# A change to a kernel

A Trainium2 kernel in raw Bass. Each change is traced through the code before it is run; then its result is given, and at the end why.

## The inputs

From the reference program:

~~~python
kernel_name = 'mk_sandwich_d1_jaxref_r4_669de5'
~~~

The reference program's inputs, by name, type and shape:

~~~text
L0_attn_x: float32 [1, 4096, 256]
L0_attn_w_qkv: float32 [256, 768]
L0_attn_b_qkv: float32 [768]
L0_attn_w_proj: float32 [256, 256]
L0_attn_b_proj: float32 [256]
L0_ffn_q_proj_w: float32 [128, 256]
L0_ffn_router_w: float32 [48, 128]
L0_ffn_aux_keys: float32 [1024, 128]
L0_ffn_aux_values: float32 [1024, 256]
L0_ffn_reliability_mask: float32 [1024]
L0_ffn_unc_w1: float32 [64, 256]
L0_ffn_unc_b1: float32 [64]
L0_ffn_unc_w2: float32 [1, 64]
L0_ffn_unc_b2: float32 [1]
L0_ffn_gate_w1: float32 []
L0_ffn_gate_bias: float32 []
~~~

## The kernel

This version passes the check below. Parts that the changes do not touch are left out, as marked.

~~~python
from contextlib import ExitStack
import concourse.bass as bass
from concourse import mybir
F32 = mybir.dt.float32
BF16 = mybir.dt.bfloat16
ALU = mybir.AluOpType
ACT = mybir.ActivationFunctionType
AX = mybir.AxisListType
P = 128
CH = 512
EPS = 1e-5
NB = 3
# ... lines 13 to 15 left out
def sandwich_kernel(nc, x, w_qkv, b_qkv, w_proj, b_proj, q_proj_w, router_w, aux_keys, aux_values,
                    reliability_mask, unc_w1, unc_b1, unc_w2, unc_b2, gate_w1, gate_bias, out):
    _, T, C = x.shape
    H = 16
    D = C // H
    NT = T // P
    NC = T // CH
    TPC = CH // P
    CC = C // P
    BOT = q_proj_w.shape[0]
    RD = router_w.shape[0]
    N = aux_keys.shape[0]
    NV = N // P
    F1 = unc_w1.shape[0]
    SCALE = float(D) ** -0.5
    RSQ = float(RD) ** -0.5
    ROWS = 6 * D
    MROWS = 3
    KG = NT // 4
    AHEAD = 2
    ITS = H * NC
    MASKROW = 64
    assert ROWS == 96 and C == 256 and T == 4096 and BOT == P and RD <= MASKROW and N == 1024
    x_t = x[0].rearrange("(t p) c -> p t c", p=P)
    out_t = out[0].rearrange("(t p) c -> p t c", p=P)
    parts_dram = nc.dram_tensor("qk_parts", (2, 3, C, T), BF16, kind="Internal").ap()
    with ExitStack() as ctx:
        def sb(name, shape, dt=F32):
            return ctx.enter_context(nc.sbuf_tensor(name, shape, dt))
        def sem(name):
            return ctx.enter_context(nc.semaphore(name))
        ps = ctx.enter_context(nc.psum_tensor("ps", [P, 8, CH], F32))
        x_sb = sb("x_sb", [P, NT, C])
        v_all = sb("v_all", [P, NT * C])
        attn = sb("attn", [P, NC * TPC * C + 4 * D])
        work = sb("work", [P, 8192])
        q_raw = sb("q_raw", [P, NB * T // 2])
        k_raw = sb("k_raw", [P, NB * T // 2])
        v_head = sb("v_head", [P, NB, NT, 32])
        o_sb = sb("o_sb", [P, CH])
        ident = sb("ident", [P, P])
        ident_bf = sb("ident_bf", [P, P], BF16)
        sel = sb("sel", [P, D + 1])
        stats = sb("stats", [P, NT, 6])
        mv = sb("mv", [P, NT, 2])
        rstd = sb("rstd", [P, NT])
        veps = sb("veps", [P, NT])
        hvar = sb("hvar", [P, NT])
# ... lines 64 to 69 left out
        q_stack = q_raw[:, :].bitcast(BF16).rearrange("p (b t) -> p b t", b=NB)
        k_stack = k_raw[:, :].bitcast(BF16).rearrange("p (b t) -> p b t", b=NB)
        v_rows = v_all[:, :].rearrange("p (t c) -> p t c", c=C)
        xn = work[:, 0:1024].rearrange("p (t c) -> p t c", t=TPC)
        xnT = work[:, 1024:2048].rearrange("p (k t) -> p k t", k=CC)
        wqkv = work[:, 2048:3584].rearrange("p (k n) -> p k n", k=CC)
        qk_f32 = work[:, 3584:4608].rearrange("p (b t) -> p b t", b=2)
        qk_rest = work[:, 4608:5632].rearrange("p (b t) -> p b t", b=2)
        qk_part = work[:, 5632:7168].bitcast(BF16).rearrange("p (b r t) -> p b r t", b=2, r=3)
# ... lines 79 to 98 stand in the diff
        keys = k_raw[:, 3072:4096].rearrange("p (v c) -> p v c", v=NV)
        keysT = k_raw[:, 4096:5120]
        rkT = k_raw[:, 5120:6144]
        qpw = q_raw[:, 0:256]
        qpT = q_raw[:, 256:512].rearrange("p (k n) -> p k n", k=CC)
        routw = q_raw[:, 512:640]
        routT = q_raw[:, 640:640 + RD]
        u1w = q_raw[:, 704:960]
        u1T = q_raw[:, 960:1088].rearrange("p (k n) -> p k n", k=CC)
        small = q_raw[:, 1088:1152]
        u1b, u2w, u2b, gw, gb = (small[:, i:i + 1] for i in range(5))
        lvs, lvm, lvr = (small[:, i:i + 1] for i in range(5, 8))
        ones = q_raw[:, 1152:1280]
        top8 = q_raw[:, 1440:1472].rearrange("p (i e) -> p i e", i=TPC)
        nbias = q_raw[:, 1280:1284]
        wsum = q_raw[:, 1284:1288]
        wrec = q_raw[:, 1288:1292]
        lv = q_raw[:, 1312:1344]
        learned = q_raw[:, 1344:1376]
        gate = q_raw[:, 1376:1408]
        gtmp = q_raw[:, 1408:1440]
# ... lines 120 to 126 stand in the diff
        consts = sem("consts")
        st_done = sem("st_done")
        rstd_done = sem("rstd_done")
        pool_own = sem("pool_own")
        xn_ready = sem("xn_ready")
# ... lines 132 to 142 left out
        exp_done = sem("exp_done")
        m_ready = sem("m_ready")
        max_used = sem("max_used")
        negmax_ready = sem("negmax_ready")
        nmparts_ready = sem("nmparts_ready")
        vhead_ready = sem("vhead_ready")
        pv_done = sem("pv_done")
        o_evac = sem("o_evac")
        comb_ready = sem("comb_ready")
        rinv_done = sem("rinv_done")
        comb_used = sem("comb_used")
        mrow_ready = sem("mrow_ready")
        mrow_done = sem("mrow_done")
        dve_passed = sem("dve_passed")
        pool_passed = sem("pool_passed")
        pe_passed = sem("pe_passed")
        w3_in = sem("w3_in")
        w3_init = sem("w3_init")
# ... lines 161 to 167 stand in the diff
        y_own = sem("y_own")
        y_evac = sem("y_evac")
        var_ready = sem("var_ready")
        rs_ready = sem("rs_ready")
        h_ready = sem("h_ready")
        hT_psum = sem("hT_psum")
        hT_ready = sem("hT_ready")
        qy_psum = sem("qy_psum")
        qy_ready = sem("qy_ready")
        rq_psum = sem("rq_psum")
        rq_ready = sem("rq_ready")
        u_psum = sem("u_psum")
        u_ready = sem("u_ready")
        l_psum = sem("l_psum")
        l_ready = sem("l_ready")
# ... lines 183 to 185 left out
        picked_ready = sem("picked_ready")
        e_ready = sem("e_ready")
        w_sum = sem("w_sum")
        wr_ready = sem("wr_ready")
        wT_psum = sem("wT_psum")
        wT_ready = sem("wT_ready")
        agg_psum = sem("agg_psum")
        agg_ready = sem("agg_ready")
# ... lines 194 to 196 left out
        g_own = sem("g_own")
        g_e = sem("g_e")
        g_a = sem("g_a")
        o_own = sem("o_own")
        o_var = sem("o_var")
# ... lines 202 to 208 stand in the diff
        block = ctx.enter_context(nc.Block())
        @block.sync
        def _(sp):
            for c in range(NC):
                sp.dma_start(x_sb[:, TPC * c:TPC * (c + 1), :], x_t[:, TPC * c:TPC * (c + 1), :]).then_inc(x_in[c], 16)
            with sp.Fori(0, NC) as c:
                for g in range(4):
                    sp.wait_ge(split_done, c * 4 + (g + 1 + CREDIT[split_done]))
                    dst = parts_dram[g // 2, :, (g % 2) * P:(g % 2 + 1) * P, bass.ds(c * CH, CH)]
# ... lines 218 to 220 left out
            def load_stack(h, b):
                for s in range(6):
                    for stack, qk, part in ((k_stack, 1, SLOT_K[s]), (q_stack, 0, SLOT_Q[s])):
                        sp.dma_start(stack[D * s:D * (s + 1), b, 0:T], parts_dram[qk, part, bass.ds(h * D, D), :]
# ... lines 225 to 227 left out
            with sp.Fori(1, H // NB) as r:
                for b in range(NB):
                    sp.wait_ge(pv_done, r * (NB * NC * KG) + ((b - 2) * NC * KG + CREDIT[pv_done]))
                    load_stack(r * NB + b, b)
            sp.wait_ge(pv_done, (H - 3) * NC * KG + CREDIT[pv_done])
            load_stack(H - 1, (H - 1) % NB)
            sp.wait_ge(pv_done, ITS * KG + CREDIT[pv_done])
            sp.wait_ge(w3_init, 3)
            for dst, src in (
                (wproj, w_proj.rearrange("(k p) n -> p k n", p=P)),
# ... lines 238 to 241 left out
                (routw[0:RD, :], router_w),
                (u1w[0:F1, :], unc_w1),
                (u1b[0:F1, :], unc_b1.rearrange("(f a) -> f a", a=1)),
                (u2w[0:F1, :], unc_w2.rearrange("a f -> f a")),
# ... lines 246 to 252 left out
            with sp.Fori(0, NC // 2) as c2:
                for b in range(2):
                    sp.wait_ge(res_ready, c2 * 2 + (b + 1 + CREDIT[res_ready]))
                    sp.dma_start(out_t[:, bass.ds(c2 * (2 * TPC) + b * TPC, TPC), :], res[b]).then_inc(out_done[b], 16)
# ... lines 257 to 260 left out
        def _(pool):
            pool.dma_start(wqkv, w_qkv.rearrange("(k p) n -> p k n", p=P)).then_inc(w_in, 16)
            pool.dma_start(bqk, b_qkv[0:2 * C].rearrange("(g p) -> p g", p=P), allow_slow_non_contiguous=True).then_inc(w_in, 16)
            for a in range(2):
                pool.dma_start(bv[:, a, :], b_qkv[2 * C:3 * C].partition_broadcast(P)).then_inc(w_in, 16)
# ... lines 266 to 268 left out
            pool.memset(o_sb[:], 1.0).then_inc(consts, 1)
# ... lines 270 to 276 left out
            pool.memset(v_head[:, :, :, D], 1.0).then_inc(consts, 1)
            pool.wait_ge(consts, 8)
            for j in range(4):
                pool.affine_select(out=sel[:], in_=sel[:], compare_op=ALU.not_equal, fill=1.0, base=-32 * j,
                                   pattern=[[-1, D + 1]], channel_multiplier=1).then_inc(consts, 1)
# ... lines 282 to 291 left out
            pool.tensor_scalar(veps[:, :], mv[:, :, 1], EPS, None, ALU.add).then_inc(pool_own, 1)
            pool.wait_ge(pool_own, 1)
            pool.tensor_tensor(rstd[:, :], veps[:, :], minus_half[:, :], ALU.pow).then_inc(rstd_done, 1)
            def copy_v(h, b):
                pool.tensor_copy(v_head[:, b, :, 0:D], v_rows[:, :, bass.ds(h * D, D)]).then_inc(vhead_ready, 1)
            pool.wait_ge(v_evac, 2 * NC + CREDIT[v_evac])
            copy_v(0, 0)
            def split_max(mi):
                pool.wait_ge(negmax_ready, mi + 1 + CREDIT[negmax_ready])
                pool.wait_ge(mrow_ready, mi + CREDIT[mrow_ready])
# ... lines 302 to 312 left out
                pool.tensor_copy(nm_parts[:, :, 2], nm_rest[:, 1, :]).then_inc(nmparts_ready, 1)
            with pool.Fori(0, AHEAD) as c:
                split_max(c)
            with pool.Fori(0, H // NB) as r:
                for b in range(NB):
                    pool.wait_ge(pv_done, r * (NB * NC * KG) + (b * NC * KG + CREDIT[pv_done]))
                    pool.sem_inc(pool_passed, 1)
                    copy_v(r * NB + (b + 1), (b + 1) % NB)
                    with pool.Fori(0, NC) as c:
                        split_max(r * (NB * NC) + c + (b * NC + AHEAD))
            with pool.Fori(ITS - NC + AHEAD, ITS) as c:
                split_max(c)
            pool.wait_ge(pv_done, ITS * KG + CREDIT[pv_done])
            pool.memset(rkT, 0.0).then_inc(w3_init, 1)
            pool.memset(ones, 1.0).then_inc(w3_init, 1)
            pool.memset(rqT, 0.0).then_inc(w3_init, 1)
# ... lines 329 to 358 stand in the diff
            def move_xnT(c):
                act.wait_ge(t_ready, c + 1)
                act.activation(xnT, ps[:, 0:2, :], ACT.Copy).then_inc(xnT_ready, 1)
            def evacuate_qk(c):
                for g in range(4):
# ... lines 364 to 366 left out
                    act.activation(qk_f32[:, g % 2, :], ps[:, 2 + g % 2, :], ACT.Identity,
                                   bias=bqk[:, g:g + 1]).then_inc(f_ready, 1)
                    act.activation(qk_part[:, g % 2, 0, :], ps[:, 2 + g % 2, :], ACT.Identity,
                                   bias=bqk[:, g:g + 1]).then_inc(f_ready, 1)
            move_xnT(0)
            with act.Fori(0, NC - 1) as c:
# ... lines 373 to 376 left out
            def move_max_row(b, c, n):
                act.wait_ge(mrow_ready, n + 1 + CREDIT[mrow_ready])
                act.activation(q_stack[ROWS:ROWS + MROWS, b, bass.ds(c * CH, CH)], ps[0:MROWS, 7, :],
                               ACT.Copy).then_inc(mrow_done, 1)
            def attend(it, next_row):
                for g in range(KG):
                    act.wait_ge(pv_done, it * KG + (g + 1))
                    for i in range(4):
                        act.wait_ge(s_ready, it * NT + (4 * g + i + 1))
                        act.activation(probs[:, g % 4, i, :], ps[:, 4 + i % 2, :], ACT.Exp,
# ... lines 387 to 395 stand in the diff
                    first = r * (NB * NC) + b * NC
                    with act.Fori(0, NC - 1) as c:
                        attend(first + c, (b, c + 1))
                    attend(first + (NC - 1), ((b + 1) % NB, 0))
# ... lines 400 to 426 stand in the diff
            act.wait_ge(g_a, 1)
            act.activation(gtmp, gate, ACT.Exp, scale=-1.0).then_inc(g_e, 1)
        @block.vector
        def _(dve):
# ... lines 431 to 435 left out
            for t in range(NT):
                dve.bn_aggr(mv[:, t, :], stats[:, t, :]).then_inc(st_done, 1)
# ... lines 438 to 440 left out
            def norm_chunk(c):
                for i in range(TPC):
                    t = c * TPC + i
                    dve.tensor_scalar(xn[:, i, :], x_sb[:, bass.ds(t, 1), :].rearrange("p a c -> p (a c)"),
                                      mv[:, bass.ds(t, 1), 0], rstd[:, bass.ds(t, 1)],
                                      ALU.subtract, ALU.mult).then_inc(xn_ready, 1)
# ... lines 447 to 455 left out
            def evacuate_v(c):
                for j in range(2):
                    dve.wait_ge(v_ready, c * 2 + (j + 1))
                    dve.tensor_tensor(v_rows[:, bass.ds(c * TPC + 2 * j, 2), :],
                                      ps[:, 4 + j, :].rearrange("p (a c) -> p a c", a=2), bv,
                                      ALU.add).then_inc(v_evac, 1)
            norm_chunk(0)
            with dve.Fori(0, NC - 1) as c:
# ... lines 464 to 473 left out
            def combine_used(it):
                o = ps[:, 7, 0:P].rearrange("p (i e) -> p i e", i=TPC)
                dve.wait_ge(comb_ready, it + 1)
                dve.reciprocal(rinv[:, :], o[:, :, D]).then_inc(rinv_done, 1)
                dve.wait_ge(rinv_done, it + 1)
                dve.tensor_tensor(attn[:, bass.ds(it * (TPC * D), TPC * D)].rearrange("p (i d) -> p i d", i=TPC),
                                  o[:, :, 0:D], rinv[:, :].unsqueeze(2).to_broadcast([P, TPC, D]),
                                  ALU.mult).then_inc(comb_used, 1)
            def row_max(mi, it):
                dve.wait_ge(negmax_ready, mi + CREDIT[negmax_ready])
                for k in range(16):
                    dve.wait_ge(m_ready, mi * 16 + (k + 1))
                    dve.tensor_reduce(partial[:, k // 4, k % 4:k % 4 + 1], ps[:, 2 * (k % 2):2 * (k % 2) + 2, :], AX.XY,
                                      ALU.max).then_inc(max_used, 1)
                    if k == 4 and it is not None:
                        combine_used(it)
# ... lines 490 to 501 stand in the diff
                (routT, ps[:, 6, 2 * P:2 * P + RD]),
                (u1T, ps[:, 6, 3 * P:4 * P].rearrange("p (k n) -> p k n", k=CC)),
            )):
                if n == 0:
                    dve.wait_ge(w3_t, 1)
                dve.tensor_copy(dst, src).then_inc(w3_e, 1)
            dve.tensor_scalar(rkT[MASKROW:MASKROW + 1, :], rkT[MASKROW:MASKROW + 1, :], float(RD) ** 0.5, None,
                              ALU.mult).then_inc(w3_e, 1)
            dve.wait_ge(w3_t, 2)
            dve.tensor_copy(rkT[0:RD, :].rearrange("p (a n) -> p a n", a=2), ps[0:RD, 0:2, :]).then_inc(w3_e, 1)
            def tile_stats(src, n, own):
                dve.sem_inc(dve_passed, 1)
                for i in range(TPC):
                    last = dve.bn_stats(stats[:, i, :], src(i))
                last.then_inc(own, 1)
                dve.wait_ge(own, n + 1)
                dve.sem_inc(dve_passed, 1)
                for i in range(TPC):
                    last = dve.bn_aggr(mv[:, i, :], stats[:, i, :])
                return last
            def x_tile(c, i):
# ... lines 523 to 535 stand in the diff
                                             ALU.subtract, ALU.mult)
                last.then_inc(y_own, 1)
# ... lines 538 to 554 stand in the diff
                dve.wait_ge(sc_psum, n + 1)
                dve.sem_inc(dve_passed, 1)
                dve.max(top8[:, i, :], sc).then_inc(top_ready, 1)
                dve.wait_ge(top_ready, n + 1)
                dve.tensor_scalar(nbias[:, i:i + 1], top8[:, i, 0:1], -RSQ, None, ALU.mult)
                dve.match_replace(picked[i % 2], top8[:, i, :], sc, TAKEN).then_inc(picked_ready, 1)
            def weigh(c, i):
                n = c * TPC + i
                dve.wait_ge(e_ready, n + 1 + CREDIT[e_ready])
                dve.wait_ge(picked_ready, n + 1)
                dve.scalar_tensor_tensor(out=wts_flat[i % 2], in0=picked_flat[i % 2], scalar=TAKEN, in1=wts_flat[i % 2],
                                         op0=ALU.is_equal, op1=ALU.mult,
                                         accum_out=wsum[:, i:i + 1]).then_inc(w_sum, 1)
                dve.wait_ge(w_sum, n + 1)
                dve.reciprocal(wrec[:, i:i + 1], wsum[:, i:i + 1]).then_inc(wr_ready, 1)
            def keep_agg(c, i):
# ... lines 571 to 593 stand in the diff
            dve.wait_ge(lv_ready, 1)
            dve.reduce_sum(lvs, lv, axis=AX.X).then_inc(lv_own, 1)
            dve.tensor_scalar(learned, learned, u2b, None, ALU.add).then_inc(g_own, 1)
            dve.wait_ge(lvt_ready, 1)
            dve.tensor_scalar(lvm, ps[:, 2, 0:1], 1.0 / T, 1e-6, ALU.mult, ALU.add).then_inc(g_own, 1)
# ... lines 599 to 601 left out
            dve.tensor_scalar(lv, lv, lvr, 0.5, ALU.mult, ALU.mult).then_inc(g_own, 1)
            dve.wait_ge(g_e, 1)
            dve.tensor_scalar(gtmp, gtmp, 1.0, None, ALU.add).then_inc(g_own, 1)
            dve.wait_ge(g_own, 5)
            dve.reciprocal(gate, gtmp).then_inc(g_own, 1)
            dve.wait_ge(g_own, 6)
            dve.scalar_tensor_tensor(out=lv, in0=gate, scalar=2.5, in1=lv, op0=ALU.mult, op1=ALU.add).then_inc(g_own, 1)
# ... lines 609 to 611 left out
            dve.tensor_scalar(gate, lv, gw, gb, ALU.mult, ALU.add).then_inc(g_a, 1)
            dve.wait_ge(g_e, 2)
            dve.tensor_scalar(gtmp, gtmp, 1.0, None, ALU.add).then_inc(g_own, 1)
            dve.wait_ge(g_own, 9)
            dve.reciprocal(gate, gtmp).then_inc(g_own, 1)
            dve.wait_ge(g_own, 10)
            with dve.Fori(0, NC // 2) as c2:
                for b in range(2):
                    c = c2 * 2 + b
                    own = c2 * 6 + 3 * b
                    dve.wait_ge(res_ready, c2 * 2 + (b + CREDIT[res_ready]))
# ... lines 623 to 630 stand in the diff
                    dve.wait_ge(o_rs, c + 1)
                    for i in range(TPC):
                        last = dve.tensor_scalar(o2[:, i, :], o2[:, i, :], mv[:, i, 0:1], rstd[:, i:i + 1],
                                                 ALU.subtract, ALU.mult)
# ... lines 635 to 637 left out
                    dve.tensor_tensor(res[b], o2, x_sb[:, bass.ds(c * TPC, TPC), :], ALU.add).then_inc(res_ready, 1)
        @block.tensor
        def _(pe):
            def transpose_chunk(src, done):
                for i in range(TPC):
                    for k in range(CC):
                        last = pe.transpose(ps[:, k, P * i:P * (i + 1)], src[:, i, P * k:P * (k + 1)], ident[:, :])
                last.then_inc(done, 1)
            def project_qk(c):
                pe.wait_ge(xnT_ready, c + 1)
                for g in range(4):
                    pe.wait_ge(f_ready, c * 8 + 2 * (g + 1))
                    for k in range(CC):
                        last = pe.matmul(ps[:, 2 + g % 2, :], wqkv[:, k, P * g:P * (g + 1)], xnT[:, k, :],
                                         start=(k == 0), stop=(k == CC - 1))
                    last.then_inc(qk_ready, 1)
            def project_v(c):
                for j in range(2):
                    pe.wait_ge(v_evac, c * 2 + (j + 1))
                    for a in range(2):
                        i = 2 * j + a
                        for k in range(CC):
                            last = pe.matmul(ps[:, 4 + j, C * a:C * (a + 1)], xnT[:, k, P * i:P * (i + 1)],
                                             wqkv[:, k, 2 * C:3 * C], start=(k == 0), stop=(k == CC - 1))
# ... lines 662 to 666 left out
            with pe.Fori(0, NC - 1) as c:
# ... lines 668 to 673 left out
            def max_pair(k, mi, b1, c):
                pe.wait_ge(max_used, mi * 16 + (k + 1))
                for e in range(2):
                    last = pe.matmul(ps[:, 2 * (k % 2) + e, :], q_stack[0:ROWS, b1, bass.ds(c * CH + (k // 4) * P, P)],
                                     k_stack[0:ROWS, b1, CH * (2 * (k % 4) + e):CH * (2 * (k % 4) + e + 1)],
                                     start=True, stop=True)
                last.then_inc(m_ready, 1)
            def score(g, i, it, b, c):
                pe.wait_ge(exp_done, it * NT + (4 * g + i + 1))
                pe.matmul(ps[:, 4 + i % 2, :], k_stack[0:ROWS + MROWS, b, P * (4 * g + i):P * (4 * g + i + 1)],
                          q_stack[0:ROWS + MROWS, b, bass.ds(c * CH, CH)], start=True, stop=True).then_inc(s_ready, 1)
            def weighted_values(g, it, b):
                pe.wait_ge(exp_done, it * NT + (4 * g + 4 + CREDIT[exp_done]))
                if g == 0:
                    pe.wait_ge(o_evac, it + 1)
                for j in range(4):
                    last = pe.matmul(ps[32 * j:32 * j + 32, 6, :], v_head[:, b, 4 * g + j, :], probs[:, g % 4, j, :],
                                     start=(g == 0), stop=(g == KG - 1))
                last.then_inc(pv_done, 1)
            def combine(it):
                pe.wait_ge(o_evac, it + 1)
                pe.wait_ge(comb_used, it + 1)
                for i in range(TPC):
                    last = pe.matmul(ps[:, 7, 32 * i:32 * i + D + 1], o_sb[:, P * i:P * (i + 1)], sel[:, :],
                                     start=True, stop=True)
                last.then_inc(comb_ready, 1)
            def max_row(n):
                pe.wait_ge(nmparts_ready, n + 1 + CREDIT[nmparts_ready])
                pe.wait_ge(comb_used, n + CREDIT[comb_used])
# ... lines 703 to 705 left out
                last.then_inc(mrow_ready, 1)
            def attend(it, b, c, ahead, next_row):
                pe.wait_ge(mrow_done, it + 1)
                for g in range(KG):
                    score(g, 0, it, b, c)
                    score(g, 1, it, b, c)
                    if g:
# ... lines 713 to 722 stand in the diff
                    if g == 4 and next_row:
                        max_row(it + 1)
                weighted_values(KG - 1, it, b)
            pe.wait_ge(stack_in[0], 16 * 12)
            with pe.Fori(0, AHEAD) as c:
                for k in range(16):
                    max_pair(k, c, 0, c)
            max_row(0)
            with pe.Fori(0, H // NB) as r:
                for b in range(NB):
# ... lines 733 to 736 left out
                    with pe.Fori(0, NC - AHEAD) as c:
                        attend(first + c, b, c, (b, c + AHEAD), True)
                    pe.wait_ge(stack_in[b1], (r + 1 + (b + 1) // NB) * (16 * 12))
                    for c in range(NC - AHEAD, NC):
                        attend(first + c, b, c, (b1, c + AHEAD - NC), True)
            first = (H - 1) * NC
            pe.wait_ge(vhead_ready, H)
            with pe.Fori(0, NC - AHEAD) as c:
                attend(c + first, 0, c, (0, c + AHEAD), True)
            attend(first + NC - 2, 0, NC - 2, None, True)
            attend(first + NC - 1, 0, NC - 1, None, False)
            combine(ITS)
# ... lines 749 to 752 left out
            for k in range(CC):
                pe.transpose(ps[:, 6, P * k:P * (k + 1)], qpw[:, P * k:P * (k + 1)], ident[:, :])
                pe.transpose(ps[:, 6, 3 * P + F1 * k:3 * P + F1 * (k + 1)], u1w[0:F1, P * k:P * (k + 1)], ident[0:F1, 0:F1])
            pe.transpose(ps[:, 6, 2 * P:2 * P + RD], routw[0:RD, :], ident[0:RD, 0:RD]).then_inc(w3_t, 1)
            pe.wait_ge(w3_e, 4)
            for a in range(2):
# ... lines 759 to 823 stand in the diff
INPUTS = ["L0_attn_x", "L0_attn_w_qkv", "L0_attn_b_qkv", "L0_attn_w_proj", "L0_attn_b_proj", "L0_ffn_q_proj_w",
          "L0_ffn_router_w", "L0_ffn_aux_keys", "L0_ffn_aux_values", "L0_ffn_reliability_mask", "L0_ffn_unc_w1",
          "L0_ffn_unc_b1", "L0_ffn_unc_w2", "L0_ffn_unc_b2", "L0_ffn_gate_w1", "L0_ffn_gate_bias"]
def kernel(**inputs):
# ... lines 828 to 841 left out
~~~

## The check

Each version is built for the chip and then run in the instruction-level simulator with its race detector on. The run must end, and the outputs must be finite and agree with the reference within bounds. A version can fail by a data race, a semaphore race, a deadlock, NaN or inf, wrong values, a read of memory that it has not written, or a refusal by the build. The simulator fills memory that was never written with NaN and refuses most reads of bytes that still belong to an earlier tile. The race detector takes semaphore waits and drains, with what follows from them, as order. Queue order serves between TensorE's matmuls and transposes, except in the row-tile case below; on another engine it does not order a compute instruction's write after an earlier compute instruction's read, whatever the distance. It also counts as data races, when nothing orders them, two engines on one PSUM bank and 32-partition quadrant, reads included; two matmuls from different row tiles of one tiling mode into one bank and quadrant; and two Pool instructions in which different Q7 cores both read or both write the same 16 partitions, the cores being counted from each operand's start partition. A wait on an engine's compute instruction covers its earlier compute instructions. Most reads of SBUF or PSUM bytes last written under another tensor's name are refused, padding included.

## Change 1, to the kernel above

~~~diff
--- before.py
+++ after.py
@@ -79,20 +79,21 @@
         bv = work[:, 7168:7680].rearrange("p (a c) -> p a c", a=2)
         bqk = work[:, 7680:7684]
         probs = work[:, :].rearrange("p (r j t) -> p r j t", r=4, j=4)
-        stage = work[:, 0:1024].rearrange("p (t c) -> p t c", t=TPC)
+        stage_a = work[:, 0:1024].rearrange("p (t c) -> p t c", t=TPC)
         aT = work[:, 1024:2048].rearrange("p (k t) -> p k t", k=CC)
         y = work[:, 2048:3072].rearrange("p (t c) -> p t c", t=TPC)
-        hT = work[:, 3072:4096].rearrange("p (k t) -> p k t", k=CC)
-        queryT = work[:, 4096:4608]
-        rqT = work[:, 4608:5120]
-        g1T = work[:, 5120:5632]
-        picked_flat = [work[:, 5632:6656], work[:, 1024:2048]]
-        wts_flat = [work[:, 6656:7680], work[:, 2048:3072]]
+        stage_h = work[:, 3072:4096].rearrange("p (t c) -> p t c", t=TPC)
+        hT = work[:, 4096:5120].rearrange("p (k t) -> p k t", k=CC)
+        queryT = work[:, 5120:5632]
+        rqT = work[:, 5632:6144]
+        g1T = work[:, 6144:6656]
+        o2 = work[:, 0:1024].rearrange("p (t c) -> p t c", t=TPC)
+        res = [work[:, 1024 * (b + 1):1024 * (b + 2)].rearrange("p (t c) -> p t c", t=TPC) for b in range(2)]
+        picked_flat = [q_raw[:, 1024 * (b + 3):1024 * (b + 4)] for b in range(2)]
+        wts_flat = [k_raw[:, 1024 * (b + 3):1024 * (b + 4)] for b in range(2)]
         picked = [v.rearrange("p (a n) -> p a n", a=2) for v in picked_flat]
         wts = [v.rearrange("p (a n) -> p a n", a=2) for v in wts_flat]
-        sc_bank = [4, 0]
-        o2 = work[:, 0:1024].rearrange("p (t c) -> p t c", t=TPC)
-        res = [work[:, 1024 * (b + 1):1024 * (b + 2)].rearrange("p (t c) -> p t c", t=TPC) for b in range(2)]
+        sc_bank = [4, 6]
         wproj = k_raw[:, 0:512].rearrange("p (k n) -> p k n", k=CC)
         bproj = k_raw[:, 512:1024].rearrange("p (a c) -> p a c", a=2)
         values = k_raw[:, 1024:3072].rearrange("p (v c) -> p v c", v=NV)
@@ -120,7 +121,8 @@
         wT = q_raw[:, 1536:2560].rearrange("p (v t) -> p v t", v=NV)
         wT2 = q_raw[:, 1536:2560].rearrange("p (a n) -> p a n", a=2)
         attn_h = attn[:, 4 * D:].rearrange("p (h t d) -> p h t d", h=H, t=NT)
-        agg = attn[:, 4 * D:].rearrange("p (t c) -> p t c", c=C)
+        def agg_tile(n):
+            return attn_h[:, :, bass.ds(n, 1), :].rearrange("p h a d -> p (h a) d")
         x_in = [sem(f"x_in{c}") for c in range(NC)]
         w_in = sem("w_in")
         primed = sem("primed")
@@ -161,7 +163,8 @@
         w3_t = sem("w3_t")
         w3_e = sem("w3_e")
         pow_own = sem("pow_own")
-        stage_ready = sem("stage_ready")
+        stage_a_ready = sem("stage_a_ready")
+        stage_h_ready = sem("stage_h_ready")
         aT_psum = sem("aT_psum")
         aT_ready = sem("aT_ready")
         y_psum = sem("y_psum")
@@ -202,7 +205,7 @@
         o_rs = sem("o_rs")
         res_ready = sem("res_ready")
         out_done = [sem("out_done0"), sem("out_done1")]
-        CREDIT = {exp_done: 2, max_used: 2, pv_done: 4, o_evac: 1, comb_used: 1, nmparts_ready: 1, negmax_ready: 1, res_ready: 1, mrow_ready: 1,
+        CREDIT = {exp_done: 2, max_used: 2, pv_done: 4, o_evac: 1, comb_used: 1, nmparts_ready: 1, negmax_ready: 1, res_ready: 1, mrow_ready: 1, y_psum: 1,
                   f_ready: 4, split_done: 2, v_evac: 2, aT_psum: 1, hT_psum: 1, y_evac: 2, e_ready: 2, wT_ready: 1,
                   agg_ready: 2, l_ready: 1, agg_psum: 1,
                   wT_psum: 2}
@@ -329,30 +332,43 @@
             pool.wait_ge(w3_init, 3)
             pool.memset(rqT[MASKROW:MASKROW + 1, :], 1.0).then_inc(w3_init, 1)
             pool.wait_ge(w3_init, 4)
-            def powers(n, have_var, rs):
+            def powers(n, rs):
                 pool.sem_inc(pool_passed, 1)
                 pool.tensor_scalar(veps[:, 0:TPC], mv[:, 0:TPC, 1], EPS, None, ALU.add).then_inc(pow_own, 1)
                 pool.wait_ge(pow_own, n)
                 pool.tensor_tensor(rstd[:, 0:TPC], veps[:, 0:TPC], minus_half[:, 0:TPC], ALU.pow).then_inc(rs, 1)
-            pool.wait_ge(comb_used, ITS + 1 + CREDIT[comb_used])
-            with pool.Fori(0, NC) as c:
+            def stage_attn(c):
                 pool.wait_ge(aT_psum, c + CREDIT[aT_psum])
                 pool.sem_inc(pool_passed, 1)
                 for i in range(TPC):
-                    last = pool.tensor_copy(stage[:, i, :].rearrange("p (h d) -> p h d", h=H),
+                    last = pool.tensor_copy(stage_a[:, i, :].rearrange("p (h d) -> p h d", h=H),
                                             attn_h[:, :, bass.ds(c * TPC + i, 1), :].rearrange("p h a d -> p (h a) d"))
-                last.then_inc(stage_ready, 1)
+                last.then_inc(stage_a_ready, 1)
+            def block_powers(c):
                 for k in range(2):
                     pool.wait_ge(var_ready, c * 2 + (k + 1))
-                    powers(c * 2 + (k + 1), var_ready, rs_ready)
-            pool.wait_ge(h_ready, NC)
-            with pool.Fori(0, NC) as c:
+                    powers(c * 2 + (k + 1), rs_ready)
+            def stage_block(c):
+                pool.wait_ge(h_ready, c + 1)
                 pool.wait_ge(hT_psum, c + CREDIT[hT_psum])
                 pool.sem_inc(pool_passed, 1)
-                pool.tensor_copy(stage, v_rows[:, bass.ds(c * TPC, TPC), :]).then_inc(stage_ready, 1)
+                pool.tensor_copy(stage_h, v_rows[:, bass.ds(c * TPC, TPC), :]).then_inc(stage_h_ready, 1)
+            pool.wait_ge(comb_used, ITS + 1 + CREDIT[comb_used])
+            stage_attn(0)
+            stage_attn(1)
+            block_powers(0)
+            stage_block(0)
+            stage_attn(2)
+            with pool.Fori(1, NC - 2) as c:
+                block_powers(c)
+                stage_block(c)
+                stage_attn(c + 2)
+            for c in range(NC - 2, NC):
+                block_powers(c)
+                stage_block(c)
             with pool.Fori(0, NC) as c:
                 pool.wait_ge(o_var, c + 1)
-                powers(c + (2 * NC + 1), o_var, o_rs)
+                powers(c + (2 * NC + 1), o_rs)
         @block.scalar
         def _(act):
             act.wait_ge(w_in, 64)
@@ -387,9 +403,6 @@
                                        scale=SCALE).then_inc(exp_done, 1)
                     if g == 4 and next_row:
                         move_max_row(*next_row, it + 1)
-                act.wait_ge(pv_done, it * KG + (KG + CREDIT[pv_done]))
-                act.wait_ge(comb_ready, it + 1)
-                act.activation(o_sb[:, :], ps[:, 6, :], ACT.Copy).then_inc(o_evac, 1)
             move_max_row(0, 0, 0)
             with act.Fori(0, H // NB) as r:
                 for b in range(NB):
@@ -400,27 +413,43 @@
             with act.Fori(0, NC - 1) as c:
                 attend(c + (H - 1) * NC, (0, c + 1))
             attend(ITS - 1, None)
-            with act.Fori(0, NC) as c:
+            def move_aT(c):
                 act.wait_ge(aT_psum, c + 1 + CREDIT[aT_psum])
+                act.wait_ge(y_psum, c * 2 + CREDIT[y_psum])
                 act.activation(aT, ps[:, 0:2, :], ACT.Copy).then_inc(aT_ready, 1)
-            with act.Fori(0, NC) as c:
+            def move_wT(c, i):
+                n = c * TPC + i
+                act.wait_ge(wT_psum, n + 1 + CREDIT[wT_psum])
+                act.wait_ge(agg_psum, n + CREDIT[agg_psum])
+                act.activation(wT2, ps[:, 0:2, :], ACT.Copy).then_inc(wT_ready, 1)
+            def exponentials(c, i):
+                n = c * TPC + i
+                act.wait_ge(picked_ready, n + 1)
+                act.wait_ge(wT_psum, n - 1 + CREDIT[wT_psum])
+                act.activation(wts[i % 2], ps[:, sc_bank[i % 2]:sc_bank[i % 2] + 2, :], ACT.Exp,
+                               bias=nbias[:, i:i + 1], scale=RSQ).then_inc(e_ready, 1)
+            def ffn_chunk(c, two_ahead):
                 act.wait_ge(hT_psum, c + 1 + CREDIT[hT_psum])
                 act.activation(hT, ps[:, 0:2, :], ACT.Copy).then_inc(hT_ready, 1)
+                act.wait_ge(qy_psum, c + 1)
+                act.activation(queryT, ps[:, 4, :], ACT.Copy).then_inc(qy_ready, 1)
+                act.wait_ge(rq_psum, c + 1)
+                act.activation(rqT[0:RD, :], ps[0:RD, 6, :], ACT.Copy).then_inc(rq_ready, 1)
                 act.wait_ge(u_psum, c + 1)
-                act.activation(g1T[0:F1, :], ps[0:F1, 3, :], ACT.Gelu, bias=u1b[0:F1, :]).then_inc(u_ready, 1)
-                act.wait_ge(qy_psum, c + 1)
-                act.activation(queryT, ps[:, 2, :], ACT.Copy).then_inc(qy_ready, 1)
-                act.wait_ge(rq_psum, c + 1)
-                act.activation(rqT[0:RD, :], ps[0:RD, 3, :], ACT.Copy).then_inc(rq_ready, 1)
-                for i in range(TPC):
-                    n = c * TPC + i
-                    act.wait_ge(picked_ready, n + 1)
-                    act.wait_ge(wT_psum, n - 1 + CREDIT[wT_psum])
-                    act.activation(wts[i % 2], ps[:, sc_bank[i % 2]:sc_bank[i % 2] + 2, :], ACT.Exp,
-                                   bias=nbias[:, i:i + 1], scale=RSQ).then_inc(e_ready, 1)
-                    act.wait_ge(wT_psum, n + 1 + CREDIT[wT_psum])
-                    act.wait_ge(agg_psum, n + CREDIT[agg_psum])
-                    act.activation(wT2, ps[:, 6:8, :], ACT.Copy).then_inc(wT_ready, 1)
+                act.activation(g1T[0:F1, :], ps[0:F1, 7, :], ACT.Gelu, bias=u1b[0:F1, :]).then_inc(u_ready, 1)
+                exponentials(c, 0)
+                if two_ahead:
+                    move_aT(c + 2)
+                move_wT(c, 0)
+                for i in range(1, TPC):
+                    exponentials(c, i)
+                    move_wT(c, i)
+            move_aT(0)
+            move_aT(1)
+            with act.Fori(0, NC - 2) as c:
+                ffn_chunk(c, True)
+            for c in range(NC - 2, NC):
+                ffn_chunk(c, False)
             act.activation(lv, hvar[:, :], ACT.Ln, bias=1.0).then_inc(lv_ready, 1)
             act.wait_ge(g_own, 3)
             act.activation(gtmp, learned, ACT.Exp, scale=-1.0).then_inc(g_e, 1)
@@ -490,12 +519,19 @@
                 dve.wait_ge(max_used, mi * 16 + (16 + CREDIT[max_used]))
                 dve.wait_ge(nmparts_ready, mi + CREDIT[nmparts_ready])
                 dve.tensor_reduce(negmax[:, :], partial[:, :, :], AX.X, ALU.max, negate=True).then_inc(negmax_ready, 1)
+            def evacuate_output(it):
+                dve.wait_ge(pv_done, it * KG + (KG + CREDIT[pv_done]))
+                dve.wait_ge(comb_ready, it + 1)
+                dve.tensor_copy(o_sb[:, :], ps[:, 6, :]).then_inc(o_evac, 1)
             with dve.Fori(0, AHEAD) as c:
                 row_max(c, None)
             with dve.Fori(0, ITS - AHEAD) as it:
                 row_max(it + AHEAD, it)
-            with dve.Fori(ITS - AHEAD, ITS + 1) as it:
+                evacuate_output(it)
+            with dve.Fori(ITS - AHEAD, ITS) as it:
                 combine_used(it)
+                evacuate_output(it)
+            combine_used(ITS)
             for n, (dst, src) in enumerate((
                 (keysT.rearrange("p (a n) -> p a n", a=2), ps[:, 4:6, :]),
                 (qpT, ps[:, 6, 0:2 * P].rearrange("p (k n) -> p k n", k=CC)),
@@ -523,13 +559,14 @@
                 return x_sb[:, bass.ds(c * TPC + i, 1), :].rearrange("p a c -> p (a c)")
             def h_tile(c, i):
                 return v_rows[:, bass.ds(c * TPC + i, 1), :].rearrange("p a c -> p (a c)")
-            with dve.Fori(0, NC) as c:
+            def project_out(c):
                 for j in range(2):
-                    dve.wait_ge(y_psum, c * 2 + (j + 1))
+                    dve.wait_ge(y_psum, c * 2 + (j + 1 + CREDIT[y_psum]))
                     dve.tensor_tensor(y[:, 2 * j:2 * j + 2, :], ps[:, 2 + j, :].rearrange("p (a c) -> p a c", a=2),
                                       bproj, ALU.add).then_inc(y_evac, 1)
                 dve.wait_ge(y_evac, c * 2 + (2 + CREDIT[y_evac]))
                 tile_stats(lambda i: y[:, i, :], c * 7, y_own).then_inc(var_ready, 1)
+            def add_block(c):
                 dve.wait_ge(rs_ready, c * 2 + 1)
                 for i in range(TPC):
                     last = dve.tensor_scalar(y[:, i, :], y[:, i, :], mv[:, i, 0:1], rstd[:, i:i + 1],
@@ -538,17 +575,21 @@
                 dve.wait_ge(y_own, c * 7 + 2)
                 xc = x_sb[:, bass.ds(c * TPC, TPC), :]
                 dve.tensor_tensor(xc, xc, y, ALU.add).then_inc(y_own, 1)
+            def block_stats(c):
                 dve.wait_ge(y_own, c * 7 + 3)
                 tile_stats(lambda i: x_tile(c, i), c * 7 + 3, y_own).then_inc(var_ready, 1)
+            def norm_block(c):
                 dve.wait_ge(rs_ready, c * 2 + 2)
                 for i in range(TPC):
                     last = dve.tensor_scalar(h_tile(c, i), x_tile(c, i), mv[:, i, 0:1], rstd[:, i:i + 1],
                                              ALU.subtract, ALU.mult)
-                last.then_inc(y_own, 1)
-                dve.wait_ge(y_own, c * 7 + 5)
-                tile_stats(lambda i: h_tile(c, i), c * 7 + 5, y_own).then_inc(y_own, 1)
+                last.then_inc(h_ready, 1)
+            def norm_stats(c):
+                dve.wait_ge(h_ready, c + 1)
+                tile_stats(lambda i: h_tile(c, i), c * 7 + 4, y_own).then_inc(y_own, 1)
+                dve.wait_ge(y_own, c * 7 + 6)
+                dve.tensor_copy(hvar[:, bass.ds(c * TPC, TPC)], mv[:, 0:TPC, 1]).then_inc(y_own, 1)
                 dve.wait_ge(y_own, c * 7 + 7)
-                dve.tensor_copy(hvar[:, bass.ds(c * TPC, TPC)], mv[:, 0:TPC, 1]).then_inc(h_ready, 1)
             def take_top(c, i):
                 n = c * TPC + i
                 sc = ps[:, sc_bank[i % 2]:sc_bank[i % 2] + 2, :]
@@ -571,23 +612,41 @@
                 n = c * TPC + i
                 dve.wait_ge(agg_psum, n + 1 + CREDIT[agg_psum])
                 dve.wait_ge(wr_ready, n + 1)
-                dve.tensor_scalar(agg[:, bass.ds(n, 1), :].rearrange("p a c -> p (a c)"), ps[:, 2 + i % 2, 0:C],
+                dve.tensor_scalar(agg_tile(n), ps[:, 2 + i % 2, 0:C].rearrange("p (h d) -> p h d", h=H),
                                   wrec[:, i:i + 1], None, ALU.mult).then_inc(agg_ready, 1)
-            with dve.Fori(0, NC) as c:
+            def ffn_chunk(c, ahead):
+                if ahead:
+                    project_out(c + 1)
+                take_top(c, 0)
+                weigh(c, 0)
                 dve.wait_ge(l_psum, c + 1)
-                dve.tensor_copy(learned[:, bass.ds(c * TPC, TPC)], ps[:, 2, 0:TPC]).then_inc(l_ready, 1)
-                take_top(c, 0)
+                dve.tensor_copy(learned[:, bass.ds(c * TPC, TPC)], ps[:, 3, 0:TPC]).then_inc(l_ready, 1)
                 take_top(c, 1)
-                weigh(c, 0)
+                if ahead:
+                    add_block(c + 1)
+                weigh(c, 1)
                 take_top(c, 2)
-                weigh(c, 1)
                 keep_agg(c, 0)
+                if ahead:
+                    block_stats(c + 1)
+                weigh(c, 2)
                 take_top(c, 3)
-                weigh(c, 2)
                 keep_agg(c, 1)
+                if ahead:
+                    norm_block(c + 1)
                 weigh(c, 3)
+                if ahead:
+                    norm_stats(c + 1)
                 keep_agg(c, 2)
                 keep_agg(c, 3)
+            project_out(0)
+            add_block(0)
+            block_stats(0)
+            norm_block(0)
+            norm_stats(0)
+            with dve.Fori(0, NC - 1) as c:
+                ffn_chunk(c, True)
+            ffn_chunk(NC - 1, False)
             def step(sem_, n, ins):
                 ins.then_inc(sem_, 1)
                 dve.wait_ge(sem_, n)
@@ -623,8 +682,9 @@
                     for i in range(TPC):
                         n = c * TPC + i
                         last = dve.scalar_tensor_tensor(
-                            out=o2[:, i, :], in0=agg[:, bass.ds(n, 1), :].rearrange("p a c -> p (a c)"),
-                            scalar=gate[:, bass.ds(n, 1)], in1=h_tile(c, i), op0=ALU.mult, op1=ALU.add)
+                            out=o2[:, i, :].rearrange("p (h d) -> p h d", h=H), in0=agg_tile(n),
+                            scalar=gate[:, bass.ds(n, 1)], in1=h_tile(c, i).rearrange("p (h d) -> p h d", h=H),
+                            op0=ALU.mult, op1=ALU.add)
                     last.then_inc(o_own, 1)
                     dve.wait_ge(o_own, own + 1)
                     tile_stats(lambda i: o2[:, i, :], own + 1, o_own).then_inc(o_var, 1)
@@ -713,10 +773,11 @@
                         weighted_values(g - 1, it, b)
                     elif ahead:
                         max_pair(0, it + AHEAD, *ahead)
+                        max_pair(1, it + AHEAD, *ahead)
                     score(g, 2, it, b, c)
                     score(g, 3, it, b, c)
                     for k in (2 * g, 2 * g + 1):
-                        if k and ahead:
+                        if g and ahead:
                             max_pair(k, it + AHEAD, *ahead)
                     if g == 1:
                         combine(it)
@@ -759,65 +820,84 @@
                 last = pe.matmul(ps[0:RD, a, :], routT, keysT[:, CH * a:CH * (a + 1)], start=True, stop=True)
             last.then_inc(w3_t, 1)
             pe.wait_ge(w3_e, 6)
-            with pe.Fori(0, NC) as c:
-                pe.wait_ge(stage_ready, c + 1)
-                transpose_chunk(stage, aT_psum)
+            def attn_transpose(c):
+                pe.wait_ge(stage_a_ready, c + 1)
+                transpose_chunk(stage_a, aT_psum)
+            def project_out(c, j):
                 pe.wait_ge(aT_ready, c + 1)
-                for j in range(2):
-                    pe.wait_ge(y_evac, c * 2 + (j + 1))
-                    for a in range(2):
-                        i = 2 * j + a
-                        for k in range(CC):
-                            last = pe.matmul(ps[:, 2 + j, C * a:C * (a + 1)], aT[:, k, P * i:P * (i + 1)], wproj[:, k, :],
-                                             start=(k == 0), stop=(k == CC - 1))
-                    last.then_inc(y_psum, 1)
+                pe.wait_ge(y_evac, c * 2 + (j + 1))
+                for a in range(2):
+                    i = 2 * j + a
+                    for k in range(CC):
+                        last = pe.matmul(ps[:, 2 + j, C * a:C * (a + 1)], aT[:, k, P * i:P * (i + 1)], wproj[:, k, :],
+                                         start=(k == 0), stop=(k == CC - 1))
+                last.then_inc(y_psum, 1)
             def lookup_scores(c, i):
                 n = c * TPC + i
-                if i:
-                    pe.wait_ge(e_ready, n + 1)
+                pe.wait_ge(e_ready, n - 1 + CREDIT[e_ready])
                 for a in range(2):
                     last = pe.matmul(ps[:, sc_bank[i % 2] + a, :], rqT[0:MASKROW + 1, P * i:P * (i + 1)],
                                      rkT[0:MASKROW + 1, CH * a:CH * (a + 1)], start=True, stop=True)
                 last.then_inc(sc_psum, 1)
-            pe.wait_ge(y_evac, 2 * NC + CREDIT[y_evac])
-            with pe.Fori(0, NC) as c:
-                pe.wait_ge(stage_ready, c + 1 + NC)
+            def ffn_chunk(c, one_ahead, two_ahead):
+                pe.wait_ge(wT_ready, c * TPC + CREDIT[wT_ready])
+                pe.wait_ge(stage_h_ready, c + 1)
+                transpose_chunk(stage_h, hT_psum)
+                pe.wait_ge(agg_ready, c * TPC + CREDIT[agg_ready])
+                if one_ahead:
+                    project_out(c + 1, 0)
+                pe.wait_ge(hT_ready, c + 1)
                 pe.wait_ge(e_ready, c * TPC + CREDIT[e_ready])
-                transpose_chunk(stage, hT_psum)
-                pe.wait_ge(hT_ready, c + 1)
-                pe.wait_ge(agg_ready, c * TPC + CREDIT[agg_ready])
                 for k in range(CC):
-                    last = pe.matmul(ps[0:F1, 3, :], u1T[:, k, :], hT[:, k, :], start=(k == 0), stop=(k == CC - 1))
+                    last = pe.matmul(ps[:, 4, :], qpT[:, k, :], hT[:, k, :], start=(k == 0), stop=(k == CC - 1))
+                last.then_inc(qy_psum, 1)
+                for k in range(CC):
+                    last = pe.matmul(ps[0:F1, 7, :], u1T[:, k, :], hT[:, k, :], start=(k == 0), stop=(k == CC - 1))
                 last.then_inc(u_psum, 1)
-                for k in range(CC):
-                    last = pe.matmul(ps[:, 2, :], qpT[:, k, :], hT[:, k, :], start=(k == 0), stop=(k == CC - 1))
-                last.then_inc(qy_psum, 1)
-                pe.wait_ge(u_ready, c + 1)
                 pe.wait_ge(qy_ready, c + 1)
-                pe.matmul(ps[0:RD, 3, :], routT, queryT, start=True, stop=True).then_inc(rq_psum, 1)
-                for i in range(TPC):
-                    last = pe.matmul(ps[:, 2, i:i + 1], g1T[0:F1, P * i:P * (i + 1)], u2w[0:F1, :], start=True, stop=True)
-                last.then_inc(l_psum, 1)
+                pe.matmul(ps[0:RD, 6, :], routT, queryT, start=True, stop=True).then_inc(rq_psum, 1)
+                if one_ahead:
+                    project_out(c + 1, 1)
                 pe.wait_ge(rq_ready, c + 1)
                 lookup_scores(c, 0)
-                pe.wait_ge(l_ready, c + 1 + CREDIT[l_ready])
+                pe.wait_ge(u_ready, c + 1)
+                lookup_scores(c, 1)
+                if one_ahead:
+                    pe.wait_ge(y_evac, c * 2 + (4 + CREDIT[y_evac]))
+                for i in range(TPC):
+                    last = pe.matmul(ps[:, 3, i:i + 1], g1T[0:F1, P * i:P * (i + 1)], u2w[0:F1, :], start=True, stop=True)
+                last.then_inc(l_psum, 1)
+                if two_ahead:
+                    attn_transpose(c + 2)
+                    pe.wait_ge(aT_ready, c + 3)
                 for i in range(TPC):
                     n = c * TPC + i
-                    if i < TPC - 1:
-                        lookup_scores(c, i + 1)
                     pe.wait_ge(wr_ready, n + 1)
                     pe.wait_ge(wT_ready, n + CREDIT[wT_ready])
                     for v in range(NV):
-                        last = pe.transpose(ps[:, 6 + v // 4, P * (v % 4):P * (v % 4 + 1)],
+                        last = pe.transpose(ps[:, v // 4, P * (v % 4):P * (v % 4 + 1)],
                                             wts_flat[i % 2][:, P * v:P * (v + 1)], ident[:, :])
                     last.then_inc(wT_psum, 1)
+                    if i + 2 < TPC:
+                        lookup_scores(c, i + 2)
                     pe.wait_ge(wT_ready, n + 1 + CREDIT[wT_ready])
+                    if i == 1:
+                        pe.wait_ge(l_ready, c + 1 + CREDIT[l_ready])
                     if i >= 2:
                         pe.wait_ge(agg_ready, n - 1 + CREDIT[agg_ready])
                     for v in range(NV):
                         last = pe.matmul(ps[:, 2 + i % 2, 0:C], wT[:, v, :], values[:, v, :],
                                          start=(v == 0), stop=(v == NV - 1))
                     last.then_inc(agg_psum, 1)
+            attn_transpose(0)
+            project_out(0, 0)
+            project_out(0, 1)
+            attn_transpose(1)
+            pe.wait_ge(aT_ready, 2)
+            with pe.Fori(0, NC - 2) as c:
+                ffn_chunk(c, True, True)
+            ffn_chunk(NC - 2, True, False)
+            ffn_chunk(NC - 1, False, False)
             pe.wait_ge(lv_own, 1)
             pe.wait_ge(agg_ready, NT + CREDIT[agg_ready])
             pe.matmul(ps[:, 2, 0:1], ones, lvs, start=True, stop=True).then_inc(lvt_ready, 1)
~~~

### Trace

1. The hunks in order.
   - Views: `stage` splits into `stage_a` (work 0:1024) and `stage_h` (3072:4096). `hT`, `queryT`, `rqT`, `g1T` move to 4096:6656. `picked_flat` moves to q_raw 3072:5120, `wts_flat` to k_raw 3072:5120, and `sc_bank` becomes [4, 6].
   - `agg` becomes `agg_tile(n)` in attn_h layout.
   - Semaphores: `stage_a_ready` and `stage_h_ready` are new, and `y_psum` gains credit 1.
   - Pool: the two loops merge into a software pipeline.
   - ScalarE: `o_sb` evacuation leaves, and the FFN is reordered.
   - VectorE: it gains `evacuate_output` and interleaves block and FFN work.
   - TensorE: `max_pair(1)` is issued earlier, and the FFN is pipelined.

2. New places. `picked_flat` lies in q_raw 3072:5120, while the phase-3 q_raw operands end at 2560. `wts_flat` lies in k_raw 3072:5120, which is exactly `keys` (3072:4096) and `keysT` (4096:5120); `rkT` at 5120:6144 is not touched. Are keys still read? `keysT` is last read by the rk matmul before `w3_t` 2. VectorE waits `w3_t` 2 and then makes its w3_e copy; TensorE waits `w3_e` 6. The first exponential follows `picked_ready`, which follows `sc_psum`, after those matmuls. Closed. q_raw holds NB*T/2 = 6144 words, so both ranges fit.

3. `rqT` moves to work 5632:6144. Pool memsets `rqT` after `pv_done` ITS*KG + 4, so the last probs read is complete. Work then holds aT 1024:2048, y 2048:3072, stage_h 3072:4096, hT 4096:5120, queryT 5120:5632, rqT to 6144 and g1T to 6656. They are disjoint. `o2` and `res` reuse 0:3072 (stage_a, aT, y), all finished by then through the g_* chain, since `lv_own` and `lvt_ready` follow every agg.

4. Attention: `evacuate_output(it)` on VectorE waits `pv_done` it*KG+8+4 and `comb_ready` it+1. `combine_used(it)` before it waits the same `comb_ready`. Can VectorE stall TensorE in a cycle? For row_max(it+2), all 16 `max_pair`s are issued within attend(it). combine(it) is issued at g=1, needing `o_evac` it+1 (credit 1: evacuations through it-1) and `comb_used` it+1 (combines through it-1). At k == 4 VectorE calls combine_used(it), needing comb_ready it+1.
   - TensorE at g=0 issues pairs 0, 1; at g=1 the loop issues 2, 3, then combine, then g=2 issues 4, 5.
   - Pair k needs max_used mi*16+k+1 with credit 2, so k-1 reductions of this row, which pair 4 gets from reductions 0..2. Reduction k == 4 precedes combine_used(it), and combine was issued earlier. No cycle.
   - max_row(it+1) at g=4 needs nmparts it+2+1, that is the split of mi = it+1, whose negmax came from row_max(it+1), run by VectorE before evacuate_output(it-1). Closed.
   - weighted_values g=0 of trip it needs o_evac it+1, so evacuation it-1, which follows row_max(it+1) in the previous VectorE trip, whose inputs came in attend(it-1). That evacuation needs pv_done of it-1, issued before. Closed.

5. Pair 1 early: `if g and ahead` skips k=0 and 1 at g=0, so each is issued once. Pair 1 needs max_used mi*16+2 with credit 2, thus all earlier rows' reductions. At g=0 the previous row finished issuing in attend(it-1). Closed. In the last trips `ahead` is None and combine_used(ITS-2), (ITS-1) and the evacuations alternate: combine(ITS-1) needs comb_used ITS, from combine_used(ITS-2). After ScalarE's loss of o_sb, its bank 6 read moves to VectorE; `pv_done` orders it after the matmuls, and the next g=0 write waits o_evac. o_sb's overwrite follows comb_ready it+1, after combine(it) read it. combine at index it+1 waits o_evac. Closed.

6. Bank conflicts in phase 3. Banks 0-1: attn transpose, hT transpose, wT. attn_transpose(0) to move_aT(0) to attn_transpose(1)? Stage_a(1) in Pool waits aT_psum 1+1, and TensorE's attn_transpose(1) comes after project_out(0,0), which waited `aT_ready` 1. Then `aT_ready` 2 precedes ffn_chunk(0), whose hT transpose waits wT_ready c*4+1. `hT_ready` c+1 is awaited before anything else uses banks 0-1; attn_transpose(c+2) follows, then aT_ready c+3 before the wT transposes. Each wT is followed by `wT_ready` n+2. Closed.

7. aT itself: move_aT(1) waits y_psum 2+1, so both matmuls of chunk 0; move_aT(c+2) waits y_psum 2(c+2)+1 = both of c+1, issued earlier in the same ffn_chunk. Closed.

8. Banks 2-3. project_out(c+1, 0) into bank 2 follows `agg_ready` c*4+2, all keep_aggs of c-1. Bank 3 for project_out(c+1,1) is covered likewise, and by keep_agg(c-1,3). VectorE project_out(c+1) reads banks 2, 3. The learned matmul into bank 3 waits y_evac 2c+4+2. agg i=0 in bank 2: y_evac waited if one_ahead. agg i=1 in bank 3 waits l_ready c+2. In the last chunk one_ahead is False, with all y_evac already met. Closed. `y_evac` also guards the write of j: for c+1, j=0 it waits 2c+3, with credit 2 meaning 2c+1 evacuations, so through j=0 of c.

9. Banks 4-5 and 6-7. qy into 4 and u into 7 wait e_ready c*4+2, all exponentials of c-1. take_top's reads of sc precede the exponentials through picked_ready. rq into bank 6, 0:RD: `qy_ready` waited. lookup_scores(c,0) into 4,5: bank 4 read by queryT copy, done. lookup_scores(c,1) into 6,7: rq_ready and u_ready waited. lookup i+2 waits e_ready n+2-1+2 = n+3, exponentials through n. Within bank 7, u and rq lie in separate banks from one another. Closed.

10. ScalarE order hT, qy, rq, u, exp(0), move_aT(c+2), move_wT(0). TensorE order transpose, project_out j=0, qy, u, rq, project j=1, sc0, sc1, learned, attn_transpose, wT0. Is stage_a(c+2) available? Pool order is block_powers(c+1), stage_block(c+1), stage_attn(c+2)... in the loop, `block_powers(c); stage_block(c); stage_attn(c + 2)` for c from 1, and prologue stage_attn(2) after stage_block(0). So stage_attn(c+2) follows stage_block(c), whose h_ready c+1 comes from VectorE norm_block(c) in the previous chunk. For stage_block(c), hT_psum is c+1 credit, met from chunk c-1. stage_attn(c+2) waits aT_psum c+3, credits 1, thus c+2 transposes. Closed, no cycle.
   VectorE: project_out(c+1), then take_top(c,0), weigh, then learned `l_psum`. TensorE's learned waits y_evac, given by project_out; fine. weigh(c,0) needs e_ready n+3, exponential of 0, before move_aT. add_block(c+1) waits rs_ready 2(c+1)+1 from Pool after stage_attn(c+2), then Pool block_powers(c+1): Pool's stage_attn(c+2) waits only aT_psum already met. Closed. take_top(c,2) needs sc of i=2, issued after wT0, which needs wr 0 and aT_ready c+3; ScalarE's move_aT needs y_psum 2c+5, both issued. Closed. ScalarE move_wT(c,0), then exponentials 1. Closed.

11. SBUF hazards on `mv`, `stats` and `rstd`: Pool reads mv after var_ready; VectorE rewrites mv in tile_stats after rs_ready, a wait later than Pool's reads. `norm_stats` overwrites mv while Pool is idle on it; norm_block read mv on VectorE, and h_ready c+1 covers it. Next, project_out(c+1) tile_stats rewrites mv after hvar's copy read it, covered by `wait y_own c*7+7`. y_own counts: project stats +1, add sub +1, add +1, block_stats +1 = c*7+4; norm_stats own at c*7+4 gives 5, aggr 6, hvar 7. Matches. Writes to y by project_out(c+1) follow y's read in y_own c*7+3. Pool rewrites veps/rstd on var_ready, after the norm reads: for rs_ready c*2+1, var_ready of block_stats follows y_own 3; for project_out the next var_ready follows y_own later. Closed.

12. agg_tile(n) writes attn_h[:, :, n, :], the same bytes stage_attn reads at tile n. keep_agg(c) follows chunk c's aT chain. hT itself: ACT rewrites after qy and u matmuls of c-1, which ScalarE awaited. g1T rewrite at c+1 needs the learned matmuls of c done: ScalarE has since waited on wT_psum of c, later on TensorE. rqT likewise. queryT too. picked rewrite by take_top(c,2) follows weigh(c,0), with wait `w_sum` n+1. wts rewrite waits wT_psum n-1+2. nbias[i] rewrite follows e_ready of weigh. wsum/wrec follow: wrec is rewritten in weigh(c+1,0) while keep_agg(c,0) read it earlier; project_out waits cover that. top8 is rewritten a chunk later, likewise. Closed.

13. Operand shapes: `agg_tile` is P,16,16 with a stepped last-tile layout, matching ps 0:C rearranged. `o2` views are 3-D with all operands [P,16,16], and the scalar slice is [P,1]. Pool `tensor_copy` already used this attn_h rearrange. Pool Q7 rule: the changed Pool instructions have operands that all start at partition 0, so same partitions, same core. Pool memsets of `rqT[64:65]` are unchanged. Closed.

14. `h_ready` now fires before norm_stats, and stage_block reads v_rows only. The final `y_psum` credit needs priming under the left-out priming lines; a CREDIT loop presumably serves all keys, but those lines are unprinted. y_psum's only increments on TensorE are ordered with primed. The riskiest new access is wT transposes over banks 0-1 beside move_aT, closed by `pe.wait_ge(aT_ready, c + 3)`. No fault is found, so a pass is forecast.

Verdict before the run: it passes the check (chance of passing: 77 in 100).

### Result

The version passed the check.

## Why change 1 passed

A near version failed with a data race:

~~~text
RaceCondition: Single-core race (core 0)
WRITE(attn) without proper synchronization with prior op READ(attn) which is Pool instruction #707, but this WRITE is only synchronized with Pool instructions through #705.
Prior Instruction I-730 :  PL TensorCopy out=[dt.float32@work_set:[[8192, 128], [1, 256]]] in=[dt.float32@attn_set:R[Pool_tmp_741][[8256, 128], [512, 16], [1, 16]]] 
[cut]
~~~

From that version to this one:

~~~diff
--- before.py
+++ after.py
@@ -122,5 +122,6 @@
         wT2 = q_raw[:, 1536:2560].rearrange("p (a n) -> p a n", a=2)
         attn_h = attn[:, 4 * D:].rearrange("p (h t d) -> p h t d", h=H, t=NT)
-        agg = attn[:, 4 * D:].rearrange("p (t c) -> p t c", c=C)
+        def agg_tile(n):
+            return attn_h[:, :, bass.ds(n, 1), :].rearrange("p h a d -> p (h a) d")
         x_in = [sem(f"x_in{c}") for c in range(NC)]
         w_in = sem("w_in")
@@ -612,5 +613,5 @@
                 dve.wait_ge(agg_psum, n + 1 + CREDIT[agg_psum])
                 dve.wait_ge(wr_ready, n + 1)
-                dve.tensor_scalar(agg[:, bass.ds(n, 1), :].rearrange("p a c -> p (a c)"), ps[:, 2 + i % 2, 0:C],
+                dve.tensor_scalar(agg_tile(n), ps[:, 2 + i % 2, 0:C].rearrange("p (h d) -> p h d", h=H),
                                   wrec[:, i:i + 1], None, ALU.mult).then_inc(agg_ready, 1)
             def ffn_chunk(c, ahead):
@@ -682,6 +683,7 @@
                         n = c * TPC + i
                         last = dve.scalar_tensor_tensor(
-                            out=o2[:, i, :], in0=agg[:, bass.ds(n, 1), :].rearrange("p a c -> p (a c)"),
-                            scalar=gate[:, bass.ds(n, 1)], in1=h_tile(c, i), op0=ALU.mult, op1=ALU.add)
+                            out=o2[:, i, :].rearrange("p (h d) -> p h d", h=H), in0=agg_tile(n),
+                            scalar=gate[:, bass.ds(n, 1)], in1=h_tile(c, i).rearrange("p (h d) -> p h d", h=H),
+                            op0=ALU.mult, op1=ALU.add)
                     last.then_inc(o_own, 1)
                     dve.wait_ge(o_own, own + 1)
~~~

The easiest break was writing the aggregate back into `attn` while Pool still stages later chunks from it. The pipeline runs `stage_attn` of later chunks beside the FFN of chunk c, so `keep_agg` may touch only tiles already staged.

`agg_tile(n)` is `attn_h[:, :, bass.ds(n, 1), :]`: the same 16 strips of 16 words that `stage_attn` copied for tile n. That copy raises `stage_a_ready`, `attn_transpose` waits `pe.wait_ge(stage_a_ready, c + 1)`, and `keep_agg` waits `agg_psum`, raised by later TensorE work. Tiles staged concurrently are other tiles.

The near version wrote `agg[:, bass.ds(n, 1), :]`, words 256n to 256n+255. Since attn_h strides 512 words per head and 16 per tile, that is one head (n // 2) of 16 tiles. For n = 0 it covers head 0, tiles 0 to 15, including tiles 8 to 15 that `stage_attn(2)` and `stage_attn(3)` read. The message shows exactly this kind of read, `[512, 16], [1, 16]`, with a WRITE of `attn` ordered only through Pool #705, not #707. The printed part of the message does not name the writer, but of the lines that differ only the one in `keep_agg` writes `attn`.

The deciding rule, from the message and the check: a write needs a wait covering another engine's earlier read of the same bytes.

On a chip. No chip run of this version is shown, and a pass in the simulator leaves that open.

The trace in hindsight. The forecast was right. Step 12 decided it: "the same bytes stage_attn reads at tile n". It gave no word map, and step 14 named the wT transposes riskiest, whereas the near version failed on `attn`.

Step 10, "Pool order is block_powers(c+1), stage_block(c+1), stage_attn(c+2)", is false; the loop pairs `block_powers(c)` and `stage_block(c)` with `stage_attn(c + 2)`, as its next words say. Step 12, "project_out waits cover that", fails for the last chunk, where `ffn_chunk(NC - 1, False)` has no project_out; there `sc_psum` in `take_top` follows TensorE's `agg_ready` wait. Step 9's "Within bank 7" is a slip: `u` is written to bank 7 and `rq` to bank 6.

The CREDIT priming in step 14 rested on left-out lines ("presumably"); the pass settles it for the simulator.

To carry over. When separate phases are pipelined and a result is written back over a buffer still being read, map the written words into the reader's layout. Check that each write hits only pieces whose reads are already ordered before it.
